# A change to a kernel

A Trainium2 kernel in Tile for eight cores. Each change is traced through the code before it is run; then its result is given, and at the end why.

## The inputs

From the reference program:

~~~python
kernel_name = 'mk_decoder_postln_d1_seqx_r4_ecc4c3'
~~~

The reference program's inputs, by name, type and shape, before any split over the cores:

~~~text
x: bfloat16 [32, 256, 256]
ctx_1024: bfloat16 [32, 120, 256]
fside_1xSxS2_0: bfloat16 [1, 256, 120]
L0_attn_Wq: bfloat16 [256, 256]
L0_attn_Wk: bfloat16 [16, 256]
L0_attn_Wv: bfloat16 [16, 256]
L0_xattn_W1: bfloat16 [256, 256]
L0_xattn_b1: bfloat16 [256]
L0_xattn_W2: bfloat16 [256, 256]
L0_xattn_b2: bfloat16 [256]
L0_ffn_Wg: bfloat16 [8, 256]
L0_ffn_W1: bfloat16 [8, 1024, 256]
L0_ffn_b1: bfloat16 [8, 1024]
L0_ffn_Wo: bfloat16 [256, 512]
L0_ffn_bo: bfloat16 [256]
~~~

## The kernel

This version passes the check below.

~~~python
import concourse.bass as bass
import concourse.tile as tile
from concourse import mybir
BF = mybir.dt.bfloat16
F32 = mybir.dt.float32
ALU = mybir.AluOpType
ACTF = mybir.ActivationFunctionType
AX = mybir.AxisListType
ALL = [list(range(8))]
GROUPS = [[0, 1], [2, 3]]
TGS = [2 * len(bs) for bs in GROUPS]
NVS = [2 * t + 7 for t in TGS]
GOF = {b: (g, 2 * i) for g, bs in enumerate(GROUPS) for i, b in enumerate(bs)}
MESH = ("core_a", "core_b", "hbm")
def input_shard_spec():
    return {
        "x": (MESH, None, None),
        "ctx_1024": (MESH, None, None),
        "L0_ffn_W1": (MESH, None, None),
        "L0_ffn_b1": (MESH, None),
    }
def kernel(tc, ins, outs):
    nc = tc.nc
    x, ctxd, fside = ins["x"], ins["ctx_1024"], ins["fside_1xSxS2_0"]
    out = outs[0]
    from contextlib import ExitStack
    with ExitStack() as es:
        cp = es.enter_context(tc.sbuf_pool(name="cp", bufs=1))
        wp = es.enter_context(tc.sbuf_pool(name="wp", bufs=2))
        sp = es.enter_context(tc.sbuf_pool(name="sp", bufs=4))
        pbig = es.enter_context(tc.psum_pool(name="pbig", bufs=2))
        po = es.enter_context(tc.psum_pool(name="po", bufs=1))
        pm = es.enter_context(tc.psum_pool(name="pm", bufs=2))
        x_n = [cp.tile([128, 2, 256], BF, name=f"x_n{b}") for b in range(4)]
        for b in range(4):
            nc.sync.dma_start(out=x_n[b][:], in_=x[b].rearrange("(t p) d -> p t d", p=128))
        wq_n = cp.tile([128, 2, 256], BF, name="wq_n")
        nc.scalar.dma_start(out=wq_n[:], in_=ins["L0_attn_Wq"].rearrange("(t p) d -> p t d", p=128))
        wkv_n = cp.tile([32, 256], BF, name="wkv_n")
        nc.scalar.dma_start(out=wkv_n[0:16, :], in_=ins["L0_attn_Wk"][:, :])
        nc.scalar.dma_start(out=wkv_n[16:32, :], in_=ins["L0_attn_Wv"][:, :])
        w1x = cp.tile([128, 2, 256], BF, name="w1x")
        nc.sync.dma_start(out=w1x[:], in_=ins["L0_xattn_W1"].rearrange("(t p) d -> p t d", p=128))
        w2x = cp.tile([128, 2, 256], BF, name="w2x")
        nc.sync.dma_start(out=w2x[:], in_=ins["L0_xattn_W2"].rearrange("(t p) d -> p t d", p=128))
        ctx_n = cp.tile([120, 4, 256], BF, name="ctx_n")
        nc.sync.dma_start(out=ctx_n[:], in_=ctxd.rearrange("b j d -> j b d"))
        fs = cp.tile([128, 2, 120], BF, name="fs")
        nc.sync.dma_start(out=fs[:], in_=fside[0].rearrange("(t p) j -> p t j", p=128))
        w1f = cp.tile([128, 8, 256], BF, name="w1f")
        nc.sync.dma_start(out=w1f[:], in_=ins["L0_ffn_W1"][0].rearrange("(k p) d -> p k d", p=128))
        wo_n = cp.tile([128, 2, 512], BF, name="wo_n")
        nc.sync.dma_start(out=wo_n[:], in_=ins["L0_ffn_Wo"].rearrange("(t p) d -> p t d", p=128))
        wg_n = cp.tile([8, 256], BF, name="wg_n")
        nc.sync.dma_start(out=wg_n[:], in_=ins["L0_ffn_Wg"][:, :])
        b1x = cp.tile([128, 2], BF, name="b1x")
        b2x = cp.tile([128, 2], BF, name="b2x")
        with nc.allow_non_contiguous_dma(reason="bias columns"):
            nc.sync.dma_start(out=b1x[:], in_=ins["L0_xattn_b1"].rearrange("(t p) -> p t", p=128))
            nc.sync.dma_start(out=b2x[:], in_=ins["L0_xattn_b2"].rearrange("(t p) -> p t", p=128))
        bo_b = cp.tile([128, 256], BF, name="bo_b")
        nc.sync.dma_start(out=bo_b[:], in_=ins["L0_ffn_bo"][:].partition_broadcast(128))
        idf = cp.tile([128, 128], F32, name="idf")
        nc.gpsimd.memset(idf[:], 0.0)
        nc.gpsimd.affine_select(out=idf[:], in_=idf[:], pattern=[[-1, 128]], compare_op=ALU.not_equal,
                                fill=1.0, base=0, channel_multiplier=1)
        ident = cp.tile([128, 128], BF, name="ident")
        nc.vector.tensor_copy(ident[:], idf[:])
        negh = cp.tile([128, 8], F32, name="negh")
        nc.gpsimd.memset(negh[:], -0.5)
        upper = cp.tile([128, 128], BF, name="upper")
        nc.gpsimd.memset(upper[:], 1.0)
        nc.gpsimd.affine_select(out=upper[:], in_=upper[:], pattern=[[1, 128]], compare_op=ALU.is_gt,
                                fill=0.0, base=0, channel_multiplier=-1)
        ones = cp.tile([128, 128], BF, name="ones")
        nc.gpsimd.memset(ones[:], 1.0)
        one8 = cp.tile([128, 8], F32, name="one8")
        nc.gpsimd.memset(one8[:], 1.0)
        iota8 = cp.tile([128, 8], F32, name="iota8")
        nc.gpsimd.iota(iota8[:], pattern=[[1, 8]], base=0, channel_multiplier=0,
                       allow_small_or_imprecise_dtypes=True)
        iotat = cp.tile([1, max(NVS)], F32, name="iotat")
        nc.gpsimd.iota(iotat[:], pattern=[[128, max(NVS)]], base=0, channel_multiplier=0,
                       allow_small_or_imprecise_dtypes=True)
        xg = [cp.tile([128, NVS[g], 256], BF, name=f"xg{g}") for g in range(2)]
        nc.gpsimd.memset(xg[1][:], 0.0)
        Xs = [nc.dram_tensor(f"Xs{g}", [NVS[g] * 128, 256], BF).ap() for g in range(2)]
        Ys = [nc.dram_tensor(f"Ys{g}", [NVS[g] * 128, 512], BF).ap() for g in range(2)]
        xg = [cp.tile([128, NVS[g], 256], BF, name=f"xg{g}") for g in range(2)]
        def T(dst, src):
            nc.tensor.transpose(dst, src, ident[0:src.shape[0], 0:src.shape[0]])
        wqT = cp.tile([128, 2, 256], BF, name="wqT")
        p = pm.tile([128, 2, 256], BF, name="p_t", tag="m")
        for kt in range(2):
            for mt in range(2):
                T(p[:, kt, mt * 128:(mt + 1) * 128], wq_n[:, mt, kt * 128:(kt + 1) * 128])
        nc.scalar.copy(wqT[:], p[:])
        wvT = cp.tile([128, 2, 16], BF, name="wvT")
        wkz = cp.tile([128, 2, 2, 4, 32], BF, name="wkz")
        nc.vector.memset(wkz[:], 0.0)
        p = pm.tile([128, 2, 32], BF, name="p_t", tag="m")
        for kt in range(2):
            T(p[:, kt, :], wkv_n[:, kt * 128:(kt + 1) * 128])
        nc.vector.tensor_copy(wvT[:], p[:, :, 16:32])
        for e in range(2):
            for kt in range(2):
                nc.vector.tensor_copy(wkz[:, kt, e, :, 16 * e:16 * e + 16],
                                      p[:, kt, 0:16].unsqueeze(1).to_broadcast([128, 4, 16]))
        xT = [cp.tile([128, 2, 256], BF, name=f"xT{b}") for b in range(4)]
        qT = [cp.tile([128, 2, 256], BF, name=f"qT{b}") for b in range(4)]
        kT = [cp.tile([128, 2, 256], BF, name=f"kT{b}") for b in range(4)]
        va = [cp.tile([128, 2, 17], BF, name=f"va{b}") for b in range(4)]
        def qkv(b):
            p = pm.tile([128, 2, 256], BF, name="p_t", tag="m")
            for kt in range(2):
                for t in range(2):
                    T(p[:, kt, t * 128:(t + 1) * 128], x_n[b][:, t, kt * 128:(kt + 1) * 128])
            nc.vector.tensor_copy(xT[b][:], p[:])
            yield
            p = pm.tile([128, 2, 256], F32, name="p_t", tag="m")
            for mt in range(2):
                for kt in range(2):
                    nc.tensor.matmul(p[:, mt, :], wqT[:, kt, mt * 128:(mt + 1) * 128], xT[b][:, kt, :],
                                     start=kt == 0, stop=kt == 1)
            nc.scalar.copy(qT[b][:], p[:])
            yield
            p = pm.tile([128, 2, 256], F32, name="p_t", tag="m")
            for e in range(2):
                for kt in range(2):
                    nc.tensor.matmul(p[:, e, :], wkz[:, kt, e].rearrange("p a b -> p (a b)"), xT[b][:, kt, :],
                                     start=kt == 0, stop=kt == 1)
            nc.vector.tensor_copy(kT[b][:], p[:])
            nc.vector.memset(va[b][:, :, 16:17], 1.0)
            yield
            p = pm.tile([128, 2, 16], F32, name="p_t", tag="m")
            for t in range(2):
                for kt in range(2):
                    nc.tensor.matmul(p[:, t, :], xT[b][:, kt, t * 128:(t + 1) * 128], wvT[:, kt, :],
                                     start=kt == 0, stop=kt == 1)
            nc.vector.tensor_copy(va[b][:, :, 0:16], p[:])
        def ln(z, outp, last=None):
            st = sp.tile([128, 2, 6], F32, name="st")
            mv = sp.tile([128, 2, 2], F32, name="mv")
            for t in range(2):
                nc.vector.bn_stats(st[:, t, :], z[:, t, :])
                nc.vector.bn_aggr(mv[:, t, :], st[:, t, :])
            rs = sp.tile([128, 2], F32, name="rs")
            ve = sp.tile([128, 2], F32, name="ve")
            nc.vector.tensor_scalar(ve[:], mv[:, :, 1], 1e-5, None, ALU.add)
            nc.gpsimd.tensor_tensor(rs[:], ve[:], negh[:, 0:2], ALU.pow)
            n = 256 if last is None else 255
            for t in range(2):
                nc.vector.tensor_scalar(outp[:, t, 0:n], z[:, t, 0:n], mv[:, t, 0:1], rs[:, t:t + 1],
                                        ALU.subtract, ALU.mult)
            if last is not None:
                for t in range(2):
                    nc.gpsimd.tensor_scalar(last[:, t:t + 1], z[:, t, 255:256], mv[:, t, 0:1], rs[:, t:t + 1],
                                            ALU.subtract, ALU.mult)
        x1 = [cp.tile([128, 2, 256], BF, name=f"x1_{b}") for b in range(4)]
        def attention(b):
            o = [po.tile([128, 16, 17], F32, name=f"o{t}", tag=f"o{t}") for t in range(2)]
            def pv(hg, Ps):
                for hh in range(4):
                    for t in range(2):
                        for kt in range(2):
                            nc.tensor.matmul(o[t][:, hg * 4 + hh, :], Ps[kt][:, hh, t * 128:(t + 1) * 128],
                                             va[b][:, kt, :], start=kt == 0, stop=kt == 1)
            prev = None
            for hg in range(4):
                mt, g0 = hg // 2, 2 * (hg % 2)
                Ps = []
                for kt in range(2):
                    s = pbig.tile([128, 4, 256], F32, name="s", tag="big")
                    for e in range(2):
                        for gi in range(2):
                            r = 32 * (g0 + gi)
                            nc.tensor.matmul(s[:, 2 * gi + e, :],
                                             kT[b][r:r + 32, e, kt * 128:(kt + 1) * 128],
                                             qT[b][r:r + 32, mt, :], start=True, stop=True)
                    P = wp.tile([128, 4, 256], BF, name="P", bufs=4)
                    nc.scalar.activation(P[:], s[:], ACTF.Exp, scale=0.25)
                    Ps.append(P)
                    yield
                if prev is not None:
                    pv(hg - 1, prev)
                prev = Ps
            yield
            pv(3, prev)
            yield
            z = wp.tile([128, 2, 256], F32, name="z1")
            for t in range(2):
                r = sp.tile([128, 16], F32, name="r16")
                nc.vector.reciprocal(r[:], o[t][:, :, 16])
                nc.vector.tensor_tensor(z[:, t, :].rearrange("p (h d) -> p h d", d=16), o[t][:, :, 0:16],
                                        r[:].unsqueeze(2).to_broadcast([128, 16, 16]), ALU.mult)
                nc.gpsimd.tensor_tensor(z[:, t, :], z[:, t, :], x_n[b][:, t, :], ALU.add)
            yield
            ln(z, x1[b])
        G = cp.tile([128, 2, 480], BF, name="G")
        mb = cp.tile([128, 4, 2, 120], F32, name="mb")
        def xprep():
            w2T = cp.tile([128, 2, 256], BF, name="w2T")
            p = pm.tile([128, 2, 256], BF, name="p_t", tag="m")
            for kt in range(2):
                for mt in range(2):
                    T(p[:, kt, mt * 128:(mt + 1) * 128], w2x[:, mt, kt * 128:(kt + 1) * 128])
            nc.vector.tensor_copy(w2T[:], p[:])
            yield
            wcT = cp.tile([128, 2, 256], BF, name="wcT")
            p = pm.tile([128, 2, 256], F32, name="p_t", tag="m")
            for it in range(2):
                for m in range(2):
                    nc.tensor.matmul(p[:, it, :], w1x[:, m, it * 128:(it + 1) * 128], w2T[:, m, :],
                                     start=m == 0, stop=m == 1)
            nc.vector.tensor_copy(wcT[:], p[:])
            yield
            wc = cp.tile([128, 2, 256], BF, name="wc")
            p = pm.tile([128, 2, 256], F32, name="p_t", tag="m")
            for ot in range(2):
                for m in range(2):
                    nc.tensor.matmul(p[:, ot, :], w2T[:, m, ot * 128:(ot + 1) * 128], w1x[:, m, :],
                                     start=m == 0, stop=m == 1)
            nc.vector.tensor_copy(wc[:], p[:])
            yield
            bc = cp.tile([128, 2], F32, name="bc")
            p = pm.tile([128, 2], F32, name="p_t", tag="m")
            for ot in range(2):
                for m in range(2):
                    nc.tensor.matmul(p[:, ot:ot + 1], w2T[:, m, ot * 128:(ot + 1) * 128], b1x[:, m:m + 1],
                                     start=m == 0, stop=m == 1)
            nc.vector.tensor_tensor(bc[:], p[:], b2x[:], ALU.add)
            bcr = cp.tile([128, 2, 128], BF, name="bcr")
            nc.vector.tensor_copy(bcr[:], bc[:].unsqueeze(2).to_broadcast([128, 2, 128]))
            yield
            ctxT = cp.tile([128, 2, 480], BF, name="ctxT")
            for kt in range(2):
                p = pm.tile([128, 480], BF, name="p_t", tag="m")
                for b in range(4):
                    T(p[:, b * 120:(b + 1) * 120], ctx_n[:, b, kt * 128:(kt + 1) * 128])
                nc.vector.tensor_copy(ctxT[:, kt, :], p[:])
            yield
            kpT = cp.tile([128, 2, 480], BF, name="kpT")
            for ot in range(2):
                p = pm.tile([128, 480], F32, name="p_t", tag="m")
                for kt in range(2):
                    nc.tensor.matmul(p[:], wcT[:, kt, ot * 128:(ot + 1) * 128], ctxT[:, kt, :],
                                     start=kt == 0, stop=kt == 1)
                nc.vector.tensor_scalar(kpT[:, ot, :], p[:], bc[:, ot:ot + 1], None, ALU.add)
            yield
            for it in range(2):
                p = pm.tile([128, 480], F32, name="p_t", tag="m")
                for ot in range(2):
                    nc.tensor.matmul(p[:], wc[:, ot, it * 128:(it + 1) * 128], kpT[:, ot, :],
                                     start=ot == 0, stop=ot == 1)
                nc.vector.tensor_scalar(G[:, it, :], p[:], 1.0 / 16, None, ALU.mult)
            yield
            p = pm.tile([128, 4, 120], F32, name="p_t", tag="m")
            for ot in range(2):
                nc.tensor.matmul(p[:].rearrange("p b j -> p (b j)"), bcr[:, ot, :], kpT[:, ot, :],
                                 start=ot == 0, stop=ot == 1)
            for t in range(2):
                nc.vector.scalar_tensor_tensor(mb[:, :, t, :], p[:], 1.0 / 16,
                                               fs[:, t, :].unsqueeze(1).to_broadcast([128, 4, 120]),
                                               ALU.mult, ALU.add)
        wall = cp.tile([128, 8, 2048], BF, name="wall")
        wgT = cp.tile([128, 2, 8], BF, name="wgT")
        woT = cp.tile([128, 4, 256], BF, name="woT")
        def fprep():
            w1c = cp.tile([128, 8, 256], BF, name="w1c")
            nc.gpsimd.tensor_tensor(w1c[:], w1f[:], w1f[:, :, 255:256].to_broadcast([128, 8, 256]), ALU.subtract)
            mine = cp.tile([128, 2, 1024], BF, name="mine")
            for kt in range(2):
                p = pm.tile([128, 8, 128], BF, name="p_t", tag="m")
                for k in range(8):
                    T(p[:, k, :], w1c[:, k, kt * 128:(kt + 1) * 128])
                nc.vector.tensor_copy(mine[:, kt, :], p[:].rearrange("p a b -> p (a b)"))
                yield
            nc.sync.dma_start(out=mine[127:128, 1, :], in_=ins["L0_ffn_b1"][:, :])
            with tc.collective(replica_groups=ALL, shared_outs=[wall[:]], sems=1) as cc:
                (recv,) = cc.sems
                inc = cc.remote_dma_broadcast_einops(wall[:], mine[:].rearrange("p a b -> p (a b)"),
                                                     remote_sem=recv, repeat="R p f -> S p R f")
                cc.wait_inc(recv, inc, acquire=[wall[:]])
            yield
            wgc = cp.tile([8, 256], BF, name="wgc")
            nc.vector.tensor_tensor(wgc[:], wg_n[:], wg_n[:, 255:256].to_broadcast([8, 256]), ALU.subtract)
            p = pm.tile([128, 2, 8], BF, name="p_t", tag="m")
            for kt in range(2):
                T(p[:, kt, :], wgc[:, kt * 128:(kt + 1) * 128])
            nc.vector.tensor_copy(wgT[:], p[:])
            yield
            p = pm.tile([128, 4, 256], BF, name="p_t", tag="m")
            for k in range(4):
                for t in range(2):
                    T(p[:, k, t * 128:(t + 1) * 128], wo_n[:, t, k * 128:(k + 1) * 128])
            nc.vector.tensor_copy(woT[:], p[:])
        def transpose_tokens(dst, src):
            p = pm.tile([128, 2, 256], BF, name="p_t", tag="m")
            for kt in range(2):
                for t in range(2):
                    T(p[:, kt, t * 128:(t + 1) * 128], src[:, t, kt * 128:(kt + 1) * 128])
            nc.vector.tensor_copy(dst[:], p[:])
        xs = [cp.tile([128, 2, 256], BF, name=f"xs{b}") for b in range(4)]
        l255 = [cp.tile([128, 2], F32, name=f"l255_{b}") for b in range(4)]
        for b in range(4):
            nc.gpsimd.memset(xs[b][:, :, 255:256], 1.0)
        def xattn(b):
            x1T = wp.tile([128, 2, 256], BF, name="x1T")
            transpose_tokens(x1T, x1[b])
            p = pm.tile([128, 2, 120], F32, name="p_t", tag="m")
            for t in range(2):
                for kt in range(2):
                    nc.tensor.matmul(p[:, t, :], x1T[:, kt, t * 128:(t + 1) * 128],
                                     G[:, kt, b * 120:(b + 1) * 120], start=kt == 0, stop=kt == 1)
            yield
            s2 = wp.tile([128, 2, 120], F32, name="s2")
            nc.vector.tensor_tensor(s2[:], p[:], mb[:, b], ALU.add)
            nm = sp.tile([128, 2], F32, name="nm")
            nc.vector.tensor_reduce(nm[:], s2[:], axis=AX.X, op=ALU.max, negate=True)
            P2 = wp.tile([128, 2, 120], BF, name="P2")
            sm = sp.tile([128, 2], F32, name="sm")
            for t in range(2):
                nc.scalar.activation(P2[:, t, :], s2[:, t, :], ACTF.Exp, bias=nm[:, t:t + 1],
                                     accum_out=sm[:, t:t + 1])
            yield
            rm = sp.tile([128, 2], F32, name="rm")
            nc.vector.reciprocal(rm[:], sm[:])
            pt = pm.tile([120, 2, 128], BF, name="p_t", tag="m")
            for t in range(2):
                T(pt[:, t, :], P2[:, t, :])
            P2T = wp.tile([120, 2, 128], BF, name="P2T")
            nc.vector.tensor_copy(P2T[:], pt[:])
            yield
            p = pm.tile([128, 2, 256], F32, name="p_t", tag="m")
            for t in range(2):
                nc.tensor.matmul(p[:, t, :], P2T[:, t, :], ctx_n[:, b, :], start=True, stop=True)
            yield
            z = wp.tile([128, 2, 256], F32, name="z2")
            for t in range(2):
                nc.vector.scalar_tensor_tensor(z[:, t, :], p[:, t, :], rm[:, t:t + 1], x1[b][:, t, :],
                                               ALU.mult, ALU.add)
            xsT = wp.tile([128, 2, 256], BF, name="xsT")
            ln(z, xs[b], last=l255[b])
            yield
            transpose_tokens(xsT, xs[b])
            yield
            gate(b, xsT)
        x2b = [cp.tile([128, 2, 256], F32, name=f"x2b{b}") for b in range(4)]
        m8 = [cp.tile([128, TGS[g], 8], F32, name=f"m8_{g}") for g in range(2)]
        mi = [cp.tile([128, TGS[g], 8], mybir.dt.uint32, name=f"mi{g}") for g in range(2)]
        wts = [cp.tile([128, TGS[g], 2], F32, name=f"wts{g}") for g in range(2)]
        posi = [cp.tile([128, 2, TGS[g]], mybir.dt.uint32, name=f"posi{g}") for g in range(2)]
        emap = [cp.tile([1, NVS[g]], mybir.dt.int32, name=f"emap{g}") for g in range(2)]
        def gate(b, xsT):
            g, t0 = GOF[b]
            p = pm.tile([128, 2, 8], F32, name="p_t", tag="m")
            for t in range(2):
                for kt in range(2):
                    nc.tensor.matmul(p[:, t, :], xsT[:, kt, t * 128:(t + 1) * 128], wgT[:, kt, :],
                                     start=kt == 0, stop=kt == 1)
            lg = sp.tile([128, 2, 8], F32, name="lg")
            nc.vector.tensor_copy(lg[:], p[:])
            for t in range(2):
                nc.vector.max(m8[g][:, t0 + t, :], lg[:, t, :])
                nc.vector.max_index(mi[g][:, t0 + t, :], m8[g][:, t0 + t, :], lg[:, t, :])
        def route(g):
            TG, NV = TGS[g], NVS[g]
            fi = sp.tile([128, 2, TG], F32, name="fi")
            nc.vector.tensor_copy(fi[:], mi[g][:, :, 0:2].rearrange("p t k -> p k t"))
            oh = wp.tile([128, 2 * TG, 8], BF, name="oh")
            nc.vector.tensor_tensor(oh[:], iota8[:].unsqueeze(1).to_broadcast([128, 2 * TG, 8]),
                                    fi[:].rearrange("p k t -> p (k t)").unsqueeze(2).to_broadcast([128, 2 * TG, 8]),
                                    ALU.is_equal)
            ohs = wp.tile([128, TG, 8], BF, name="ohs")
            nc.vector.tensor_tensor(ohs[:], oh[:, 0:TG, :], oh[:, TG:2 * TG, :], ALU.add)
            p = pm.tile([128, TG + 1, 8], F32, name="p_t", tag="m")
            nc.tensor.matmul(p[:, 0:TG, :].rearrange("p a b -> p (a b)"), upper[:],
                             ohs[:].rearrange("p a b -> p (a b)"),
                             start=True, stop=False, skip_group_check=True)
            for t in range(TG):
                nc.tensor.matmul(p[:, t + 1:, :], ones[:], ohs[:, t:t + 1, :].to_broadcast([128, TG - t, 8]),
                                 start=False, stop=t == TG - 1, skip_group_check=True)
            c0 = sp.tile([128, 8], F32, name="c0")
            nc.vector.tensor_scalar(c0[:], p[:, TG, :], 63.5, 1073741824.0, ALU.add, ALU.add)
            cnt = sp.tile([128, 8], F32, name="cnt")
            nc.vector.tensor_scalar(cnt[:], c0[:], -1073741824.0, None, ALU.add)
            inc = sp.tile([128, 8], F32, name="inc")
            nc.vector.tensor_tensor_scan(inc[:], one8[:], cnt[:], 0.0, ALU.mult, ALU.add)
            base = sp.tile([128, 8], F32, name="base")
            nc.vector.tensor_tensor(base[:], inc[:], cnt[:], ALU.subtract)
            slot = sp.tile([128, TG, 8], F32, name="slot")
            nc.vector.tensor_tensor(slot[:], p[:, 0:TG, :], base[:].unsqueeze(1).to_broadcast([128, TG, 8]), ALU.add)
            pr = sp.tile([128, 2, TG, 8], F32, name="pr")
            nc.vector.tensor_tensor(pr[:], oh[:].rearrange("p (k t) e -> p k t e", k=2),
                                    slot[:].unsqueeze(1).to_broadcast([128, 2, TG, 8]), ALU.mult)
            pf = sp.tile([128, 2, TG], F32, name="pf")
            nc.vector.tensor_reduce(pf[:], pr[:], axis=AX.X, op=ALU.add)
            nc.vector.tensor_copy(posi[g][:], pf[:])
            ge = sp.tile([1, NV, 8], F32, name="ge", bufs=2)
            nc.vector.tensor_tensor(ge[:], iotat[:, 0:NV].unsqueeze(2).to_broadcast([1, NV, 8]),
                                    inc[0:1, :].unsqueeze(1).to_broadcast([1, NV, 8]), ALU.is_ge)
            ef = sp.tile([1, NV], F32, name="ef")
            nc.vector.tensor_reduce(ef[:], ge[:], axis=AX.X, op=ALU.add)
            nc.vector.tensor_scalar(emap[g][:], ef[:], 7.0, 2048.0, ALU.min, ALU.mult)
        def weights(g):
            TG = TGS[g]
            d = sp.tile([128, TG, 8], F32, name="d8")
            nc.vector.tensor_tensor(d[:], m8[g][:], m8[g][:, :, 0:1].to_broadcast([128, TG, 8]), ALU.subtract)
            eg = sp.tile([128, TG, 8], F32, name="eg")
            nc.scalar.activation(eg[:], d[:], ACTF.Exp)
            zs = sp.tile([128, TG], F32, name="zs")
            nc.vector.tensor_reduce(zs[:], eg[:], axis=AX.X, op=ALU.add)
            us = sp.tile([128, TG], F32, name="us")
            nc.vector.tensor_tensor(us[:], eg[:, :, 0], eg[:, :, 1], ALU.add)
            dn = sp.tile([128, TG], F32, name="dn")
            nc.vector.scalar_tensor_tensor(dn[:], zs[:], 1e-9, us[:], ALU.mult, ALU.add)
            rd = sp.tile([128, TG], F32, name="rd")
            nc.vector.reciprocal(rd[:], dn[:])
            nc.vector.scalar_tensor_tensor(wts[g][:], eg[:, :, 0:2], 0.5, rd[:].unsqueeze(2).to_broadcast([128, TG, 2]),
                                           ALU.mult, ALU.mult)
            sc = sp.tile([128, TG], F32, name="sc")
            nc.vector.tensor_tensor(sc[:], us[:], rd[:], ALU.mult)
            for bb, b in enumerate(GROUPS[g]):
                for t in range(2):
                    q = sc[:, 2 * bb + t:2 * bb + t + 1]
                    nc.vector.scalar_tensor_tensor(x2b[b][:, t, 0:255], bo_b[:, 0:255], q, xs[b][:, t, 0:255],
                                                   ALU.mult, ALU.add)
                    nc.vector.scalar_tensor_tensor(x2b[b][:, t, 255:256], bo_b[:, 255:256], q, l255[b][:, t:t + 1],
                                                   ALU.mult, ALU.add)
        def dispatch(g):
            TG, NV = TGS[g], NVS[g]
            scat = []
            for tt in range(TG):
                for k in range(2):
                    d = nc.gpsimd.indirect_dma_start(
                        out=Xs[g][:, :],
                        out_offset=bass.IndirectOffsetOnAxis(ap=posi[g][:, k, tt:tt + 1], axis=0),
                        in_=xs[GROUPS[g][tt // 2]][:, tt % 2, :], in_offset=None,
                        bounds_check=NV * 128 - 1, oob_is_err=False)
                    for o in scat:
                        tc.declare_no_dep(d.ins, o, reason="slots of two pairs differ")
                    scat.append(d.ins)
            cuts = [0, NV // 4, NV // 2, NV]
            for c0, c1 in zip(cuts, cuts[1:]):
                ld = nc.sync.dma_start(out=xg[g][:, c0:c1, :],
                                       in_=Xs[g].rearrange("(v p) d -> p v d", p=128)[:, c0:c1, :])
                for o in scat:
                    tc.add_manual_dep(ld.ins, o.name,
                                      mybir.DependencyInfo(mybir.DependencyClass.Sync, mybir.DependencyReason.DATA),
                                      reason="all scatters land first")
        wflat = wall[:].rearrange("p e f -> p (e f)")
        def expert(g, v):
            p = pm.tile([128, 2, 128], BF, name="p_t", tag="m")
            for kt in range(2):
                T(p[:, kt, :], xg[g][:, v, kt * 128:(kt + 1) * 128])
            xgT = wp.tile([128, 2, 128], BF, name="xgT")
            nc.scalar.copy(xgT[:], p[:])
            h = pbig.tile([128, 2, 512], F32, name="h", tag="big")
            off = nc.values_load(emap[g][0:1, v:v + 1], engines=[mybir.EngineType.PE],
                                 min_val=0, max_val=7 * 2048,
                                 skip_runtime_bounds_check_because="the map is clamped to the last expert")
            for c in (1, 0):
                for kt in range(2):
                    w0 = kt * 1024 + c * 512
                    nc.tensor.matmul(h[:, c, :], xgT[:, kt, :],
                                     wflat[:, w0:w0 + 7 * 2048 + 512][:, bass.ds(off, 512)],
                                     start=kt == 0, stop=kt == 1)
            th = wp.tile([128, 512], BF, name="th")
            nc.scalar.activation(th[:], h[:, 1, :], ACTF.Tanh, scale=0.5)
            u = wp.tile([128, 512], BF, name="u", bufs=4)
            nc.vector.scalar_tensor_tensor(u[:], th[:], 1.0, h[:, 0, :], ALU.add, ALU.mult)
            nc.sync.dma_start(out=Ys[g][v * 128:(v + 1) * 128, :], in_=u[:])
        res = [cp.tile([128, 2, 256], BF, name=f"res{b}") for b in range(4)]
        every = [cp.tile([128, 8, 512], BF, name=f"every{b}") for b in range(4)]
        def combine(b):
            g, t0 = GOF[b]
            z = wp.tile([128, 2, 256], F32, name="z3")
            for t in range(2):
                tt = t0 + t
                gt = pbig.tile([128, 4, 128], F32, name="gt", tag="big")
                for k in range(2):
                    c = wp.tile([128, 512], BF, name="cg", bufs=4)
                    nc.gpsimd.indirect_dma_start(
                        out=c[:], out_offset=None, in_=Ys[g][:, :],
                        in_offset=bass.IndirectOffsetOnAxis(ap=posi[g][:, k, tt:tt + 1], axis=0),
                        bounds_check=NVS[g] * 128 - 1, oob_is_err=False)
                    dg = wp.tile([128, 128], BF, name="dg")
                    nc.vector.tensor_scalar(dg[:], ident[:], wts[g][:, tt, k:k + 1], None, ALU.mult)
                    for m in range(4):
                        nc.tensor.matmul(gt[:, m, :], c[:, m * 128:(m + 1) * 128], dg[:],
                                         start=(k == 0 and m == 0), stop=k == 1, skip_group_check=True)
                gts = wp.tile([128, 4, 128], BF, name="gts")
                nc.scalar.copy(gts[:], gt[:])
                p = pm.tile([128, 256], F32, name="p_t", tag="m")
                for k in range(4):
                    nc.tensor.matmul(p[:], gts[:, k, :], woT[:, k, :], start=k == 0, stop=k == 3)
                nc.vector.tensor_tensor(z[:, t, :], p[:], x2b[b][:, t, :], ALU.add)
            ln(z, res[b])
            with tc.collective(replica_groups=ALL, shared_outs=[every[b][:]], sems=1) as cc:
                (recv,) = cc.sems
                inc = cc.remote_dma_broadcast_einops(every[b][:], res[b][:].rearrange("p a b -> p (a b)"),
                                                     remote_sem=recv, repeat="R p f -> S p R f")
                cc.wait_inc(recv, inc, acquire=[every[b][:]])
            for t in range(2):
                nc.sync.dma_start(
                    out=out.rearrange("(r b) (t p) d -> b t p r d", b=4, p=128)[b, t],
                    in_=every[b][:, :, t * 256:(t + 1) * 256])
        def steps(gen):
            for _ in gen:
                yield
        def run(gen):
            for _ in gen:
                pass
        def chain(*gens):
            for gen in gens:
                yield from gen
        def each(fn, *args):
            for a in args:
                fn(*a)
                yield
        def weave(main, side, ratio):
            acc = 0.0
            for _ in main:
                acc += ratio
                while acc >= 1:
                    acc -= 1
                    next(side, None)
            run(side)
        run(qkv(0))
        for g in range(2):
            nc.vector.memset(xg[g][:], 0.0)
            nc.sync.dma_start(out=Xs[g].rearrange("(p v) d -> p (v d)", p=128),
                              in_=xg[g][:].rearrange("p v d -> p (v d)"))
        weave(attention(0), chain(fprep(), qkv(1), xprep()), 1.5)
        weave(attention(1), chain(xattn(0), qkv(2)), 1)
        weave(attention(2), chain(xattn(1), each(route, (0,)), each(dispatch, (0,)), qkv(3)), 1)
        weights(0)
        weave(attention(3), chain(xattn(2), each(expert, *[(0, v) for v in range(4)])), 1)
        weave(xattn(3), each(expert, *[(0, v) for v in range(4, 8)]), 0.7)
        route(1)
        dispatch(1)
        for v in range(8, NVS[0]):
            expert(0, v)
        weights(1)
        for b in range(2):
            combine(b)
        for v in range(NVS[1]):
            expert(1, v)
        for b in range(2, 4):
            combine(b)
~~~

## The check

Each version is built for the chip and then run in the instruction-level simulator with its race detector on. The run must end, and the outputs must be finite and agree with the reference within bounds. A version can fail by a data race, a semaphore race, a deadlock, NaN or inf, wrong values, a read of memory that it has not written, or a refusal by the build. The simulator fills memory that was never written with NaN and refuses most reads of bytes that still belong to an earlier tile. Tile gives a tile its slot at its first write; tiles of one tag take their slots in the order in which the code first writes them, while other ready work may be reordered; a deadlock over slots is found when the kernel is built.

## Change 1, to the kernel above

~~~diff
--- before.py
+++ after.py
@@ -28,7 +28,7 @@
         cp = es.enter_context(tc.sbuf_pool(name="cp", bufs=1))
         wp = es.enter_context(tc.sbuf_pool(name="wp", bufs=2))
         sp = es.enter_context(tc.sbuf_pool(name="sp", bufs=4))
-        pbig = es.enter_context(tc.psum_pool(name="pbig", bufs=2))
+        ps = es.enter_context(tc.psum_pool(name="ps", bufs=4))
         po = es.enter_context(tc.psum_pool(name="po", bufs=1))
         pm = es.enter_context(tc.psum_pool(name="pm", bufs=2))
         x_n = [cp.tile([128, 2, 256], BF, name=f"x_n{b}") for b in range(4)]
@@ -60,14 +60,18 @@
             nc.sync.dma_start(out=b2x[:], in_=ins["L0_xattn_b2"].rearrange("(t p) -> p t", p=128))
         bo_b = cp.tile([128, 256], BF, name="bo_b")
         nc.sync.dma_start(out=bo_b[:], in_=ins["L0_ffn_bo"][:].partition_broadcast(128))
-        idf = cp.tile([128, 128], F32, name="idf")
-        nc.gpsimd.memset(idf[:], 0.0)
-        nc.gpsimd.affine_select(out=idf[:], in_=idf[:], pattern=[[-1, 128]], compare_op=ALU.not_equal,
+        ident = cp.tile([128, 128], BF, name="ident")
+        nc.gpsimd.memset(ident[:], 0.0)
+        nc.gpsimd.affine_select(out=ident[:], in_=ident[:], pattern=[[-1, 128]], compare_op=ALU.not_equal,
                                 fill=1.0, base=0, channel_multiplier=1)
-        ident = cp.tile([128, 128], BF, name="ident")
-        nc.vector.tensor_copy(ident[:], idf[:])
         negh = cp.tile([128, 8], F32, name="negh")
         nc.gpsimd.memset(negh[:], -0.5)
+        mask = cp.tile([128, 8], F32, name="mask")
+        nc.gpsimd.memset(mask[:], 1.0)
+        nc.gpsimd.affine_select(out=mask[:], in_=mask[:], pattern=[[-16, 8]], compare_op=ALU.is_ge,
+                                fill=0.0, base=0, channel_multiplier=1)
+        nc.gpsimd.affine_select(out=mask[:], in_=mask[:], pattern=[[16, 8]], compare_op=ALU.is_ge,
+                                fill=0.0, base=15, channel_multiplier=-1)
         upper = cp.tile([128, 128], BF, name="upper")
         nc.gpsimd.memset(upper[:], 1.0)
         nc.gpsimd.affine_select(out=upper[:], in_=upper[:], pattern=[[1, 128]], compare_op=ALU.is_gt,
@@ -84,9 +88,18 @@
                        allow_small_or_imprecise_dtypes=True)
         xg = [cp.tile([128, NVS[g], 256], BF, name=f"xg{g}") for g in range(2)]
         nc.gpsimd.memset(xg[1][:], 0.0)
-        Xs = [nc.dram_tensor(f"Xs{g}", [NVS[g] * 128, 256], BF).ap() for g in range(2)]
-        Ys = [nc.dram_tensor(f"Ys{g}", [NVS[g] * 128, 512], BF).ap() for g in range(2)]
-        xg = [cp.tile([128, NVS[g], 256], BF, name=f"xg{g}") for g in range(2)]
+        Xs = [nc.dram_tensor(f"Xs{g}", [NVS[g] * 128, 258], BF).ap() for g in range(2)]
+        Cs = [nc.dram_tensor(f"Cs{g}", [TGS[g] * 256, 512], BF).ap() for g in range(2)]
+        xg = [cp.tile([128, NVS[g], 258], BF, name=f"xg{g}") for g in range(2)]
+        I32 = mybir.dt.int32
+        nc.vector.memset(xg[0][:], 0.0)
+        nc.gpsimd.memset(xg[0][:].bitcast(I32)[:, :, 128:129], 1 << 20)
+        xs = [[cp.tile([128, 2, 258], BF, name=f"xs{b}_{k}") for k in range(2)] for b in range(4)]
+        for b in range(4):
+            for k in range(2):
+                nc.gpsimd.memset(xs[b][k][:, :, 255:256], 1.0)
+                nc.gpsimd.iota(xs[b][k][:].bitcast(I32)[:, :, 128:129], pattern=[[256, 2]],
+                               base=256 * GOF[b][1] + k, channel_multiplier=2)
         def T(dst, src):
             nc.tensor.transpose(dst, src, ident[0:src.shape[0], 0:src.shape[0]])
         wqT = cp.tile([128, 2, 256], BF, name="wqT")
@@ -96,19 +109,16 @@
                 T(p[:, kt, mt * 128:(mt + 1) * 128], wq_n[:, mt, kt * 128:(kt + 1) * 128])
         nc.scalar.copy(wqT[:], p[:])
         wvT = cp.tile([128, 2, 16], BF, name="wvT")
-        wkz = cp.tile([128, 2, 2, 4, 32], BF, name="wkz")
-        nc.vector.memset(wkz[:], 0.0)
+        wkr = cp.tile([128, 2, 8, 16], BF, name="wkr")
         p = pm.tile([128, 2, 32], BF, name="p_t", tag="m")
         for kt in range(2):
             T(p[:, kt, :], wkv_n[:, kt * 128:(kt + 1) * 128])
+        for kt in range(2):
+            nc.vector.tensor_copy(wkr[:, kt], p[:, kt, 0:16].unsqueeze(1).to_broadcast([128, 8, 16]))
         nc.vector.tensor_copy(wvT[:], p[:, :, 16:32])
-        for e in range(2):
-            for kt in range(2):
-                nc.vector.tensor_copy(wkz[:, kt, e, :, 16 * e:16 * e + 16],
-                                      p[:, kt, 0:16].unsqueeze(1).to_broadcast([128, 4, 16]))
         xT = [cp.tile([128, 2, 256], BF, name=f"xT{b}") for b in range(4)]
         qT = [cp.tile([128, 2, 256], BF, name=f"qT{b}") for b in range(4)]
-        kT = [cp.tile([128, 2, 256], BF, name=f"kT{b}") for b in range(4)]
+        kT = [wp.tile([128, 8, 256], BF, name="kT", bufs=3) for b in range(4)]
         va = [cp.tile([128, 2, 17], BF, name=f"va{b}") for b in range(4)]
         def qkv(b):
             p = pm.tile([128, 2, 256], BF, name="p_t", tag="m")
@@ -124,13 +134,19 @@
                                      start=kt == 0, stop=kt == 1)
             nc.scalar.copy(qT[b][:], p[:])
             yield
-            p = pm.tile([128, 2, 256], F32, name="p_t", tag="m")
-            for e in range(2):
-                for kt in range(2):
-                    nc.tensor.matmul(p[:, e, :], wkz[:, kt, e].rearrange("p a b -> p (a b)"), xT[b][:, kt, :],
-                                     start=kt == 0, stop=kt == 1)
-            nc.vector.tensor_copy(kT[b][:], p[:])
-            nc.vector.memset(va[b][:, :, 16:17], 1.0)
+            p = pm.tile([128, 256], F32, name="p_t", tag="m")
+            for kt in range(2):
+                nc.tensor.matmul(p[:], wkr[:, kt].rearrange("p a b -> p (a b)"), xT[b][:, kt, :],
+                                 start=kt == 0, stop=kt == 1)
+            kr = wp.tile([128, 256], BF, name="kr")
+            nc.vector.tensor_copy(kr[:], p[:])
+            if b == 0:
+                for j in range(8):
+                    nc.vector.tensor_scalar(kT[b][:, j, :], kr[:], mask[:, j:j + 1], None, ALU.mult)
+            else:
+                nc.gpsimd.tensor_tensor(kT[b][:], kr[:].unsqueeze(1).to_broadcast([128, 8, 256]),
+                                        mask[:].unsqueeze(2).to_broadcast([128, 8, 256]), ALU.mult)
+            nc.gpsimd.memset(va[b][:, :, 16:17], 1.0)
             yield
             p = pm.tile([128, 2, 16], F32, name="p_t", tag="m")
             for t in range(2):
@@ -159,33 +175,26 @@
         x1 = [cp.tile([128, 2, 256], BF, name=f"x1_{b}") for b in range(4)]
         def attention(b):
             o = [po.tile([128, 16, 17], F32, name=f"o{t}", tag=f"o{t}") for t in range(2)]
-            def pv(hg, Ps):
-                for hh in range(4):
+            def pv(j, Ps):
+                for mt in range(2):
                     for t in range(2):
                         for kt in range(2):
-                            nc.tensor.matmul(o[t][:, hg * 4 + hh, :], Ps[kt][:, hh, t * 128:(t + 1) * 128],
+                            nc.tensor.matmul(o[t][:, mt * 8 + j, :], Ps[kt][:, mt, t * 128:(t + 1) * 128],
                                              va[b][:, kt, :], start=kt == 0, stop=kt == 1)
             prev = None
-            for hg in range(4):
-                mt, g0 = hg // 2, 2 * (hg % 2)
+            for j in range(8):
                 Ps = []
                 for kt in range(2):
-                    s = pbig.tile([128, 4, 256], F32, name="s", tag="big")
-                    for e in range(2):
-                        for gi in range(2):
-                            r = 32 * (g0 + gi)
-                            nc.tensor.matmul(s[:, 2 * gi + e, :],
-                                             kT[b][r:r + 32, e, kt * 128:(kt + 1) * 128],
-                                             qT[b][r:r + 32, mt, :], start=True, stop=True)
-                    P = wp.tile([128, 4, 256], BF, name="P", bufs=4)
+                    s = ps.tile([128, 2, 256], F32, name="s", tag="s")
+                    nc.tensor.matmul(s[:], kT[b][:, j, kt * 128:(kt + 1) * 128], qT[b][:], start=True, stop=True)
+                    P = wp.tile([128, 2, 256], BF, name="P", bufs=6)
                     nc.scalar.activation(P[:], s[:], ACTF.Exp, scale=0.25)
                     Ps.append(P)
+                    if kt == 1 and prev is not None:
+                        pv(j - 1, prev)
                     yield
-                if prev is not None:
-                    pv(hg - 1, prev)
                 prev = Ps
-            yield
-            pv(3, prev)
+            pv(7, prev)
             yield
             z = wp.tile([128, 2, 256], F32, name="z1")
             for t in range(2):
@@ -300,10 +309,7 @@
                 for t in range(2):
                     T(p[:, kt, t * 128:(t + 1) * 128], src[:, t, kt * 128:(kt + 1) * 128])
             nc.vector.tensor_copy(dst[:], p[:])
-        xs = [cp.tile([128, 2, 256], BF, name=f"xs{b}") for b in range(4)]
         l255 = [cp.tile([128, 2], F32, name=f"l255_{b}") for b in range(4)]
-        for b in range(4):
-            nc.gpsimd.memset(xs[b][:, :, 255:256], 1.0)
         def xattn(b):
             x1T = wp.tile([128, 2, 256], BF, name="x1T")
             transpose_tokens(x1T, x1[b])
@@ -340,9 +346,10 @@
                 nc.vector.scalar_tensor_tensor(z[:, t, :], p[:, t, :], rm[:, t:t + 1], x1[b][:, t, :],
                                                ALU.mult, ALU.add)
             xsT = wp.tile([128, 2, 256], BF, name="xsT")
-            ln(z, xs[b], last=l255[b])
-            yield
-            transpose_tokens(xsT, xs[b])
+            ln(z, xs[b][0], last=l255[b])
+            nc.vector.tensor_copy(xs[b][1][:, :, 0:255], xs[b][0][:, :, 0:255])
+            yield
+            transpose_tokens(xsT, xs[b][0])
             yield
             gate(b, xsT)
         x2b = [cp.tile([128, 2, 256], F32, name=f"x2b{b}") for b in range(4)]
@@ -423,7 +430,7 @@
             for bb, b in enumerate(GROUPS[g]):
                 for t in range(2):
                     q = sc[:, 2 * bb + t:2 * bb + t + 1]
-                    nc.vector.scalar_tensor_tensor(x2b[b][:, t, 0:255], bo_b[:, 0:255], q, xs[b][:, t, 0:255],
+                    nc.vector.scalar_tensor_tensor(x2b[b][:, t, 0:255], bo_b[:, 0:255], q, xs[b][0][:, t, 0:255],
                                                    ALU.mult, ALU.add)
                     nc.vector.scalar_tensor_tensor(x2b[b][:, t, 255:256], bo_b[:, 255:256], q, l255[b][:, t:t + 1],
                                                    ALU.mult, ALU.add)
@@ -435,7 +442,7 @@
                     d = nc.gpsimd.indirect_dma_start(
                         out=Xs[g][:, :],
                         out_offset=bass.IndirectOffsetOnAxis(ap=posi[g][:, k, tt:tt + 1], axis=0),
-                        in_=xs[GROUPS[g][tt // 2]][:, tt % 2, :], in_offset=None,
+                        in_=xs[GROUPS[g][tt // 2]][k][:, tt % 2, :], in_offset=None,
                         bounds_check=NV * 128 - 1, oob_is_err=False)
                     for o in scat:
                         tc.declare_no_dep(d.ins, o, reason="slots of two pairs differ")
@@ -455,39 +462,47 @@
                 T(p[:, kt, :], xg[g][:, v, kt * 128:(kt + 1) * 128])
             xgT = wp.tile([128, 2, 128], BF, name="xgT")
             nc.scalar.copy(xgT[:], p[:])
-            h = pbig.tile([128, 2, 512], F32, name="h", tag="big")
+            h = [ps.tile([128, 512], F32, name=f"h{c}", tag="s") for c in range(2)]
             off = nc.values_load(emap[g][0:1, v:v + 1], engines=[mybir.EngineType.PE],
                                  min_val=0, max_val=7 * 2048,
                                  skip_runtime_bounds_check_because="the map is clamped to the last expert")
             for c in (1, 0):
                 for kt in range(2):
                     w0 = kt * 1024 + c * 512
-                    nc.tensor.matmul(h[:, c, :], xgT[:, kt, :],
+                    nc.tensor.matmul(h[c][:], xgT[:, kt, :],
                                      wflat[:, w0:w0 + 7 * 2048 + 512][:, bass.ds(off, 512)],
                                      start=kt == 0, stop=kt == 1)
             th = wp.tile([128, 512], BF, name="th")
-            nc.scalar.activation(th[:], h[:, 1, :], ACTF.Tanh, scale=0.5)
+            nc.scalar.activation(th[:], h[1][:], ACTF.Tanh, scale=0.5)
             u = wp.tile([128, 512], BF, name="u", bufs=4)
-            nc.vector.scalar_tensor_tensor(u[:], th[:], 1.0, h[:, 0, :], ALU.add, ALU.mult)
-            nc.sync.dma_start(out=Ys[g][v * 128:(v + 1) * 128, :], in_=u[:])
+            nc.vector.scalar_tensor_tensor(u[:], th[:], 1.0, h[0][:], ALU.add, ALU.mult)
+            d = nc.gpsimd.indirect_dma_start(
+                out=Cs[g][:, :],
+                out_offset=bass.IndirectOffsetOnAxis(ap=xg[g][:].bitcast(I32)[:, v, 128:129], axis=0),
+                in_=u[:], in_offset=None, bounds_check=TGS[g] * 256 - 1, oob_is_err=False)
+            for o in cscat[g]:
+                tc.declare_no_dep(d.ins, o, reason="every pair has a row of its own")
+            cscat[g].append(d.ins)
+        cscat = [[], []]
         res = [cp.tile([128, 2, 256], BF, name=f"res{b}") for b in range(4)]
-        every = [cp.tile([128, 8, 512], BF, name=f"every{b}") for b in range(4)]
+        every = [wp.tile([128, 8, 512], BF, name="every", bufs=2) for b in range(4)]
         def combine(b):
             g, t0 = GOF[b]
             z = wp.tile([128, 2, 256], F32, name="z3")
             for t in range(2):
                 tt = t0 + t
-                gt = pbig.tile([128, 4, 128], F32, name="gt", tag="big")
+                c = wp.tile([128, 2, 512], BF, name="cg", bufs=3)
+                ld = nc.sync.dma_start(out=c[:], in_=Cs[g].rearrange("(t p k) d -> t p k d", p=128, k=2)[tt])
+                for o in cscat[g]:
+                    tc.add_manual_dep(ld.ins, o.name,
+                                      mybir.DependencyInfo(mybir.DependencyClass.Sync, mybir.DependencyReason.DATA),
+                                      reason="all rows land first")
+                gt = ps.tile([128, 4, 128], F32, name="gt", tag="s")
                 for k in range(2):
-                    c = wp.tile([128, 512], BF, name="cg", bufs=4)
-                    nc.gpsimd.indirect_dma_start(
-                        out=c[:], out_offset=None, in_=Ys[g][:, :],
-                        in_offset=bass.IndirectOffsetOnAxis(ap=posi[g][:, k, tt:tt + 1], axis=0),
-                        bounds_check=NVS[g] * 128 - 1, oob_is_err=False)
-                    dg = wp.tile([128, 128], BF, name="dg")
+                    dg = wp.tile([128, 128], BF, name="dg", bufs=4)
                     nc.vector.tensor_scalar(dg[:], ident[:], wts[g][:, tt, k:k + 1], None, ALU.mult)
                     for m in range(4):
-                        nc.tensor.matmul(gt[:, m, :], c[:, m * 128:(m + 1) * 128], dg[:],
+                        nc.tensor.matmul(gt[:, m, :], c[:, k, m * 128:(m + 1) * 128], dg[:],
                                          start=(k == 0 and m == 0), stop=k == 1, skip_group_check=True)
                 gts = wp.tile([128, 4, 128], BF, name="gts")
                 nc.scalar.copy(gts[:], gt[:])
@@ -528,14 +543,13 @@
             run(side)
         run(qkv(0))
         for g in range(2):
-            nc.vector.memset(xg[g][:], 0.0)
             nc.sync.dma_start(out=Xs[g].rearrange("(p v) d -> p (v d)", p=128),
-                              in_=xg[g][:].rearrange("p v d -> p (v d)"))
-        weave(attention(0), chain(fprep(), qkv(1), xprep()), 1.5)
-        weave(attention(1), chain(xattn(0), qkv(2)), 1)
-        weave(attention(2), chain(xattn(1), each(route, (0,)), each(dispatch, (0,)), qkv(3)), 1)
+                              in_=xg[0][:, 0:NVS[g], :].rearrange("p v d -> p (v d)"))
+        weave(attention(0), chain(qkv(1), xprep()), 0.7)
+        weave(attention(1), chain(xattn(0), qkv(2), fprep()), 0.8)
+        weave(attention(2), chain(qkv(3), xattn(1), each(route, (0,)), each(dispatch, (0,))), 0.8)
         weights(0)
-        weave(attention(3), chain(xattn(2), each(expert, *[(0, v) for v in range(4)])), 1)
+        weave(attention(3), chain(xattn(2), each(expert, *[(0, v) for v in range(4)])), 0.6)
         weave(xattn(3), each(expert, *[(0, v) for v in range(4, 8)]), 0.7)
         route(1)
         dispatch(1)
~~~

### Trace

1. Hunks in the diff's order.
   - Pool `pbig` (2 slots of two banks) becomes `ps` (4 slots of one bank).
   - `ident` is built directly in BF, and `mask` [128, 8] is new.
   - `Xs` and `xg` widen to 258 columns, `Ys` is replaced by `Cs`, and `xs` becomes two tiles per batch with an int32 row number at word 128.
   - `wkz` becomes `wkr`, and `kT` becomes [128, 8, 256] in `wp` with bufs=3.
   - `qkv` forms `kr` and masks it into eight copies.
   - `attention` loops over 8 values of `j`, with tag `s` and `P` bufs=6.
   - `xattn` and `weights` use `xs[b][0]`, and a copy fills `xs[b][1]`.
   - `expert` uses two `h` banks and scatters `u` to `Cs`.
   - `combine` loads `c` from `Cs`, and `every` gets bufs=2.
   - The weaves are reordered: `fprep()` moves from beside `attention(0)` to the tail of the chain beside `attention(1)`.

2. PSUM: `ps` takes 4 banks. `o0` and `o1` take 16·17·4 = 1088 bytes each, so 2 banks. `pm` takes 2. The total is 8, the full count. `s` is 2·256·4 = 2048 bytes, and each `h` is 2048. Every matmul output stays in one bank.

3. SBUF: `every` falls from 32768 to 16384 bytes per partition. `kT` grows from 4096 to 12288, `xs` from 4096 to 8256, `cg` by 2048, and `kr` adds 1024. `P` falls by 2048. The net is a decrease.

4. Does the masked K select the right head? `mask[p, j]` keeps p−16j ≥ 0 and 16j+15−p ≥ 0, which is block j. For j=0 these are partitions 0–15, for j=7 partitions 112–127. The product over all 128 partitions with `qT[b][:, mt]` then gives head mt·8+j. `pv` writes `o[t][:, mt * 8 + j, :]`, which agrees.

5. Can `kT` with three slots stall? `kT[3]` is first written by `qkv(3)` beside `attention(2)`. It takes the slot of `kT[0]`, whose last reader is in `attention(0)`, which is complete in code order. `P` uses two tiles per `j`, and `pv(j - 1, prev)` follows the second, so at most four are held among six slots. No cycle arises.

6. Row numbers: `xs[b][k][:].bitcast(I32)` is [128, 2, 129], so word 128 covers columns 256–257, apart from column 255. Its value is 256·t0 + k + 256t + 2p. `Cs[g].rearrange("(t p k) d -> t p k d", p=128, k=2)` puts row 256t+2p+k at the same place. The last row for TG=4 is 1023, the bound `TGS[g] * 256 - 1`. Empty slots of `Xs` carry 1<<20 from `xg[0]` and fall to the bounds check. Both `NVS` are 15, so `xg[0][:, 0:NVS[g], :]` fills each `Xs` wholly. This closes the addressing.

7. Ordering through `Cs`: the scatters' mutual dependencies are dropped only between distinct rows, and every `ld` in `combine` gets a Sync edge from each entry of `cscat[g]`. `cscat` is assigned before the first call of `expert`. For g=0 all 15 experts are traced before `combine(0)`; for g=1 likewise before `combine(2)`. All real rows are written before the load. On the read side, `Cs` is covered because each pair has one slot.

8. Moved work: which tiles does `fprep` write, and who reads them? It writes `wall`, `wgT` (`nc.vector.tensor_copy(wgT[:], p[:])`), `woT` and its own tiles. `wall` is read in `expert`, first called beside `attention(3)`. `woT` is read in `combine`. Both come after `weave(attention(1), ...)`, which ends with `run(side)`. `wgT` is read in `gate`, called at the end of `xattn(b)`.

9. The chain run by hand: it is `chain(xattn(0), qkv(2), fprep())`. `chain` exhausts one generator before it starts the next. `xattn(0)` yields six times: after the `G` matmuls, after the exponentials, after `P2T`, after the context matmuls, after `ln` with the copy, and after `transpose_tokens`. The seventh `next` runs `gate(0, xsT)` and flows on into `qkv(2)`. Only after the three yields of `qkv(2)` does the first statement of `fprep` run, and its `wgT` copy comes later still.

10. Could an earlier line write `wgT`? The weave beside `attention(0)` is now `chain(qkv(1), xprep())`. `xprep` writes `G`, `mb` and its own tiles. `wgT = cp.tile([128, 2, 8], BF, name="wgT")` only declares the tile. No memset or DMA touches it. So `nc.tensor.matmul(p[:, t, :], xsT[:, kt, ...], wgT[:, kt, :], ...)` of `gate(0)` is traced when no write of `wgT` has been traced. Step 8's safety for `wall` and `woT` does not extend to `wgT`.

11. Could reordering of ready work rescue it? Dependencies follow trace order, so the later write stands as a write after the read. The read has no producer to wait for. A tile gets its slot at its first write, so at that read `wgT` has neither written bytes nor a slot. The ratio 0.8 changes only the interleaving with `attention(1)`, not the order inside the chain. The fault is on every schedule.

12. Remaining places: `gate(1)` is after `fprep` and reads a written `wgT`. `xs[b][1]` gets columns 0–254 from the copy, 255 from the memset and 256–257 from the iota, so the scatter reads only written bytes. `va` has its ones column written before `pv`.

13. Ranking: the other new accesses close. The certain fault is the read of `wgT` in `gate(0)` before anything writes it, which should surface as an access to unwritten memory. If such a read were let through, NaN in the logits would follow, and a refusal when the kernel is built is the other less likely form. The forecast is a failure by reading memory that was never written.

Verdict before the run: it reads memory that it has not written, or goes out of bounds (chance of passing: 3 in 100).

### Result

The version read memory that it had not written, or went out of bounds.

~~~text
concourse.bass_interp.WorkerFailure: Worker process crashed during simulation: 1 (exit code 1), 2 (exit code 1), 3 (exit code 1), 4 (exit code 1), 5 (exit code 1), 6 (exit code 1), 7 (exit code 1), 8 (exit code 1)
Worker 1 raised RuntimeError: Attempt to read data for sbuf tensor wgT_236 (id: 67) accessed memory that's uninitialized
(The other workers' errors are in this exception's `raised`, and on stderr.)
~~~

## Trying a fix

Steps 9 to 11 found this fault: the message's `wgT_236`, read uninitialized on workers 1 to 8, is the `wgT` that `gate(0, xsT)` reads. A repair must put `fprep()` before `xattn(0)`; moving it to the head of this chain keeps it beside `attention(1)`.

~~~diff
--- before.py
+++ after.py
@@ -547,5 +547,5 @@
                               in_=xg[0][:, 0:NVS[g], :].rearrange("p v d -> p (v d)"))
         weave(attention(0), chain(qkv(1), xprep()), 0.7)
-        weave(attention(1), chain(xattn(0), qkv(2), fprep()), 0.8)
+        weave(attention(1), chain(fprep(), xattn(0), qkv(2)), 0.8)
         weave(attention(2), chain(qkv(3), xattn(1), each(route, (0,)), each(dispatch, (0,))), 0.8)
         weights(0)
~~~

`chain` exhausts `fprep()` first, so the copy into `wgT` precedes `gate(0)`, and `wall` and `woT` stay ahead of their readers. `qkv(2)` still ends before `attention(2)`. No tile is added and no space total changes. The remaining risk is a second fault hidden by the early stop, in the `Cs` scatters, the masked keys or the two-slot `every` shared by collectives; the addressing and order there appear sound. Chance of passing: 86 in 100.

The patched version passed the check.

The pass confirms the cause and shows no second fault; the patched version was not run on a chip. The patch cures the fault and keeps `fprep()` beside `attention(1)`, but places `xattn(0)` and `qkv(2)` behind its whole trace. "A repair must put `fprep()` before `xattn(0)`" is too strong: splitting off its `wgT` part ahead of `gate(0)` would also serve. "On workers 1 to 8" overstates: the printed `wgT` line is worker 1's.

## Why change 1 failed

The rule, from the check's text, is that a read needs an earlier write of the same bytes. Tile derives its dependencies from traced order, so a write traced after a read can only be made to follow it. Before the change, `chain(fprep(), qkv(1), xprep())` beside `attention(0)` was drained before `xattn(0)` began.

A chip would be harmed, as the code shows: the gate of batch 0 would multiply by whatever SBUF held (not run).

The trace in hindsight. The forecast was right, and by the real cause. Steps 9 and 10 decided it: the chain's order, then the search for any earlier writer. Both hold.

The result settles the doubt in step 13 between a refused build and a simulator failure: the build finished, and a worker stopped at the read. The message confirms the missing bytes of step 11 but says nothing on its remark about the slot. That run did not reach the later `Cs` traffic of steps 6 and 7. The patched version ran through it and passed, which agrees with the trace's naming of no second fault.

To carry over. When a preparation generator is moved later in a hand-written interleaving, list every tile it writes and find the first traced reader of each one separately; a late reader of one tile does not clear the others.
